# A change to a kernel

A Trainium2 kernel in raw Bass. Each change is traced through the code before it is run; then its result is given, and at the end why.

## The inputs

The reference program's inputs, by name, type and shape:

~~~text
x: float32 [3125, 96]
src: int32 [103125]
dst: int32 [103125]
edge_attr_32: float32 [103125, 32]
L0_gnn_W: float32 [3, 96, 96]
L0_gnn_att_src: float32 [3, 4, 24]
L0_gnn_att_dst: float32 [3, 4, 24]
L0_gnn_bias: float32 [3, 96]
L1_gnn_W1: float32 [96, 96]
L1_gnn_b1: float32 [96]
L1_gnn_W2: float32 [96, 96]
L1_gnn_b2: float32 [96]
L1_gnn_gamma: float32 [96]
L1_gnn_beta: float32 [96]
L1_gnn_eps: float32 [1]
L2_gnn_qW: float32 [96, 96]
L2_gnn_kW: float32 [96, 96]
L2_gnn_vW: float32 [96, 96]
L3_gnn_We: float32 [32, 96]
L3_gnn_be: float32 [96]
L3_gnn_W1: float32 [96, 96]
L3_gnn_b1: float32 [96]
L3_gnn_W2: float32 [96, 96]
L3_gnn_b2: float32 [96]
L3_gnn_gamma: float32 [96]
L3_gnn_beta: float32 [96]
~~~

## The kernel

This version passes the check below. Parts that the changes do not touch are left out, as marked.

~~~python
import math
import concourse.bass as bass
from concourse import mybir
from contextlib import ExitStack, nullcontext
N, D, E, ED, HEADS, LAYERS = 3125, 96, 103125, 32, 4, 3
DH = D // HEADS
P = 128
NT = -(-N // P)
NP = NT * P
NFULL = N // P
NREST = N - NFULL * P
ET = -(-E // P)
EREST = E - (P - 1) * ET
G = 13
# ... lines 15 to 19 left out
VW = 32
# ... lines 21 to 25 left out
TB = 16
GROUP_ROWS = TB * P
SORTED_TILES = -(-(ET + NT) // TB) * TB
SORTED_GROUPS = SORTED_TILES // TB
# ... lines 30 to 32 left out
BANK_BLOCKS = 5
# ... lines 34 to 41 left out
f32, bf16, i32, u16 = mybir.dt.float32, mybir.dt.bfloat16, mybir.dt.int32, mybir.dt.uint16
# ... lines 43 to 48 left out
    def __init__(self, eng, sem, base=0):
        self.eng, self.sem, self.base, self.n = eng, sem, base, 0
# ... lines 51 to 57 left out
def held(eng, turn, sem, value):
    if not isinstance(value, int) or value > 0:
        eng.wait_ge(sem, value)
        eng.sem_inc(turn, 1)
# ... lines 62 to 65 left out
def program(nc, a, out):
    ctx = ExitStack()
    with ctx:
        sb = lambda n, s, d=f32: ctx.enter_context(nc.sbuf_tensor(n, s, d))
# ... lines 70 to 77 left out
        ident = sb("ident", [P, P])
        y = sb("y", [P, NT, D])
        with ExitStack() as c2:
# ... lines 81 to 86 left out
            def project(layer, cur):
                with ExitStack() as c3:
                    xT = c3.enter_context(nc.sbuf_tensor(f"xT{layer}", [D, NP], f32))
                    gat_project(nc, a, layer, cur, ident, xT, hx, wext, arow, att)
                    source_rows(nc, f"sr{layer}", xT, wext, src_row)
# ... lines 92 to 123 left out
def begin(nc, a, x, ident, wext, arow, counts, edges, project):
    ctx = ExitStack()
    with ctx:
        ctx.enter_context(nc.cleanup_on_exit())
        sb = lambda n, s, d=f32: ctx.enter_context(nc.sbuf_tensor("pl" + n, s, d))
        sem = lambda n: nc.alloc_semaphore("st" + n)
# ... lines 130 to 134 left out
        earlier, before, ones = (sb(n, [P, P], bf16) for n in ("earlier", "before", "ones"))
# ... lines 136 to 140 left out
        same = sb("same", [P, G, P], bf16)
# ... lines 142 to 160 left out
        members_made, counted, hist_kept, summed, base_made, base_stored, rank_ready, rank_used, slots_made, stored = (
            sem(n) for n in ("members_made", "counted", "hist_kept", "summed", "base_made", "base_stored", "rank_ready", "rank_used", "slots_made", "stored"))
# ... lines 163 to 167 left out
        with nc.Block() as block:
            @block.sync
            def _(sp):
# ... lines 171 to 175 left out
                for ap, t in ((a["src"], src_i), (a["dst"], dst_i)):
                    for lo, hi in ((0, 112), (112, P - 1)):
                        sp.dma_start(t[lo:hi, :], ap[lo * ET:hi * ET].rearrange("(p t) -> p t", t=ET)).then_inc(loaded, 16)
# ... lines 179 to 198 left out
                sp.dma_start(edges["column"][:, :].rearrange("(p c) o -> p (c o)", p=P), column_i[:]).then_inc(stored, 16)
# ... lines 200 to 203 left out
                sp.wait_ge(rows_cleared, 16 * SORTED_GROUPS)
            @block.gpsimd
            def _(pool):
                nc.gpsimd.memset(ident[:], 0.0).then_inc(const_made, 1)
# ... lines 208 to 218 left out
            def _(dve):
# ... lines 220 to 228 left out
                nc.vector.memset(unused_row[:, :, ED:ED + 1], -1.0).then_inc(row_made, 1)
# ... lines 230 to 238 left out
            def _(pool):
                pool.wait_ge(zeroed, 16 * len(counts) * (ZEROS + 1))
                for t in range(ET):
# ... lines 242 to 246 left out
                    nc.gpsimd.indirect_dma_start(counts[t % 2][:, :], bass.IndirectOffsetOnAxis(ap=cell_slot[:, g % 2, j:j + 1], axis=0),
                                                 cell_add[:, g % 2, j:j + 1], None, compute_op=ALU.add).then_inc(added[t % 2], 16)
# ... lines 249 to 251 left out
            def _(pe):
# ... lines 253 to 268 left out
                def prefix():
# ... lines 270 to 276 left out
                    last.then_inc(summed, 1)
# ... lines 278 to 295 left out
            def _(dve):
# ... lines 297 to 302 left out
                nc.vector.scalar_tensor_tensor(cell[:], cell[:], float(NP), slot_f[:], ALU.mult, ALU.add).then_inc(cells_made, 1)
                dve.wait_ge(cells_made, 1)
                def count(g):
# ... lines 306 to 308 left out
                    nc.vector.tensor_tensor(same[:], rows[:, 0:G * P].rearrange("p (t c) -> p t c", c=P),
                                            key.unsqueeze(2).to_broadcast([P, G, P]), ALU.is_equal).then_inc(rows_free, 1)
# ... lines 311 to 324 left out
                def members():
# ... lines 326 to 332 left out
                    nc.vector.tensor_tensor(member[:], block_f[:].unsqueeze(2).to_broadcast([P, ET, NT]), block_id[:].unsqueeze(1).to_broadcast([P, ET, NT]),
                                            ALU.is_equal).then_inc(members_made, 1)
# ... lines 335 to 340 left out
                def bases():
                    dve.wait_ge(summed, 1)
# ... lines 343 to 351 left out
                    nc.vector.scalar_tensor_tensor(base[:], first_tile[:].unsqueeze(1).to_broadcast([P, T_CHUNKS, NT]), float(P),
                                                   psB[:, 0:T_CHUNKS * NT].rearrange("p (c b) -> p c b", b=NT), ALU.mult, ALU.add).then_inc(base_made, 1)
# ... lines 354 to 370 left out
                for g in range(NG):
# ... lines 372 to 380 left out
                    if g == RANKS_AT + len(pieces):
# ... lines 382 to 386 left out
                        nc.vector.tensor_tensor(block_i[:], block_i[:], part_i[:], ALU.add).then_inc(slots_made, 1)
def transpose_and_project(nc, tag, cur, ident, xT, project=None, outer=None, entry=None):
    ctx = ExitStack()
    with ctx:
        if outer is None:
            ctx.enter_context(nc.cleanup_on_exit())
        sb = lambda n, s, d=f32: ctx.enter_context(nc.sbuf_tensor(tag + n, s, d))
        sem = lambda n: nc.alloc_semaphore(tag + n)
# ... lines 395 to 398 left out
        with (nullcontext(outer) if outer else nc.Block()) as block:
            more = project(ctx, block, sem, sb) if project else None
            @block.tensor
            def _(pe):
# ... lines 403 to 410 left out
                if more:
                    weights, width, ready, keep = more
# ... lines 413 to 422 left out
            def _(act):
                for n, (t, k) in enumerate(groups):
                    act.wait_ge(turned, n + 1)
                    nc.scalar.activation(xT[:, t * P:(t + k) * P], psT[:, n % 2, 0:k * P], ACT.Copy).then_inc(evacuated, 1)
            if more:
                @block.vector
                def _(dve):
                    weights, width, ready, keep = more
# ... lines 431 to 433 left out
                    for n, (t, k) in enumerate(groups):
                        dve.wait_ge(projected, n + 1)
                        keep.group(psH[:, n % 2, 0:k * width].rearrange("p (t w) -> p t w", w=width), t, k).then_inc(kept, 1)
# ... lines 437 to 440 left out
def gat_project(nc, a, layer, cur, ident, xT, hx, wext, arow, att, outer=None, entry=None):
    WE = D + 2 * HEADS
    def project(ctx, block, sem, sb):
        prod = sb("prod", [D, 2, D])
        w_loaded, steps, weights_made = (sem(n) for n in ("w_loaded", "steps", "weights_made"))
        if layer:
            @block.sync
            def _(sp):
                load_gat_weights(sp, a, layer, wext, arow, w_loaded)
        def start(dve):
            if layer:
                dve.wait_ge(w_loaded, 48)
            step = Chain(dve, steps)
            for k in range(2):
                step(nc.vector.tensor_tensor(prod[:, k, :], wext[:, 0:D], arow[:, k, :], ALU.mult))
                nc.vector.reduce_sum(wext[:, D + k * HEADS:D + (k + 1) * HEADS], prod[:, k, :].rearrange("p (h c) -> p h c", c=DH),
                                     axis=AX.X).then_inc(weights_made, 1)
            nc.vector.memset(hx[:, :, :, VC:VW], 0.0)
            step(nc.vector.memset(hx[:, :, :, DH:VC], 1.0))
        def group(ps, t, k):
            for j in range(k):
                nc.vector.tensor_copy(hx[:, t + j, :, 0:DH], ps[:, j, 0:D].rearrange("p (h c) -> p h c", c=DH))
            return nc.vector.tensor_copy(att[:, t:t + k, :], ps[:, :, D:WE])
        return wext[:], WE, lambda pe: pe.wait_ge(weights_made, 2), Keep(start, group)
    return transpose_and_project(nc, f"gp{layer}", cur, ident, xT, project, outer, entry)
def make_tables(nc, a, ident, halves_rows, log_counts, edges):
    ctx = ExitStack()
    with ctx:
        ctx.enter_context(nc.cleanup_on_exit())
        sb = lambda n, s, d=f32: ctx.enter_context(nc.sbuf_tensor("mt" + n, s, d))
        sem = lambda n: nc.alloc_semaphore("mt" + n)
        RING = 3
# ... lines 473 to 478 left out
        loaded = [sem(f"loaded{k}") for k in range(RING)]
        logs_stored = [sem(f"logs_stored{k}") for k in range(OUTS)]
        tiny_made, summed, turned, log_made, logs_made = (sem(n) for n in ("tiny_made", "summed", "turned", "log_made", "logs_made"))
        pieces = [(j, k) for j in range(NB) for k in range(NB)]
        scatter, _ = edge_scatter(nc, ctx, a, edges, "mts", *TABLE_GROUPS)
        with nc.Block() as block:
# ... lines 485 to 489 left out
            def _(sp):
# ... lines 491 to 494 left out
                for n, (j, k) in enumerate(pieces):
                    if n >= RING:
                        sp.wait_ge(summed, n - RING + 1)
                    for w, part in enumerate(halves_rows):
                        sp.dma_start(half[:, n % RING, w], part[k * BW:(k + 1) * BW, j * BW:(j + 1) * BW].rearrange("(t p) c -> p t c", p=P)).then_inc(loaded[n % RING], 16)
# ... lines 500 to 507 left out
            def _(pe):
                for n in range(len(pieces)):
                    pe.wait_ge(summed, n + 1)
# ... lines 511 to 528 left out
            def _(dve):
                nc.vector.memset(tiny[:], TINY).then_inc(tiny_made, 1)
                def add_parts(n):
                    dve.wait_ge(loaded[n % RING], 32 * (n // RING + 1))
                    if n >= OUTS:
                        dve.wait_ge(turned, BT * (n - OUTS + 1))
                    nc.vector.tensor_tensor(cnt[:, n % OUTS], half[:, n % RING, 0], half[:, n % RING, 1], ALU.add).then_inc(summed, 1)
# ... lines 536 to 541 left out
def source_rows(nc, tag, xT, wext, src_row, outer=None, projected=None):
    ctx = ExitStack()
    with ctx:
        if outer is None:
            ctx.enter_context(nc.cleanup_on_exit())
        sem = lambda n: nc.alloc_semaphore(tag + n)
# ... lines 548 to 550 left out
        with (nullcontext(outer) if outer else nc.Block()) as block:
            @block.tensor
            def _(pe):
                if projected:
                    pe.wait_ge(*projected)
                for n, (h, c, m) in enumerate(chunks):
                    if n >= 4:
                        pe.wait_ge(row_kept, n - 3)
                    nc.tensor.matmul(ps[:, n % 4, 0:m], wext[:, D + h:D + h + 1].to_broadcast([D, P]), xT[:, c:c + m], start=True, stop=True).then_inc(row_ready, 1)
            @block.scalar
            def _(act):
                for n, (h, c, m) in enumerate(chunks):
                    act.wait_ge(row_ready, n + 1)
                    nc.scalar.activation(src_row[:, h, c:c + m], ps[:, n % 4, 0:m], ACT.Copy, scale=1.0 - SLOPE).then_inc(row_kept, 1)
    return row_kept, len(chunks)
def edge_scatter(nc, ctx, a, edges, tag, first, last):
    sb = lambda n, s, d=f32: ctx.enter_context(nc.sbuf_tensor(tag + n, s, d))
    sem = lambda n: nc.alloc_semaphore(tag + n)
    STAGES = 2
# ... lines 570 to 572 left out
    feat = sb("feat", [P, STAGES, G, ED])
# ... lines 574 to 577 left out
    def steps(pool):
        pool.dma_start(slot[:], edges["slot"][:, first * G:last * G]).then_inc(tables_loaded, 16)
        pool.dma_start(ends[:], edges["ends"][:, first * G:last * G, :]).then_inc(tables_loaded, 16)
        nc.gpsimd.memset(feat[:], 0.0).then_inc(feat_cleared, 1)
# ... lines 582 to 586 left out
        def load(i):
# ... lines 588 to 591 left out
            pool.dma_start(rows[0:P - 1, :], most[:, g * G * ED:(g + 1) * G * ED]).then_inc(feat_loaded[k], 16)
            n = min(G, EREST - g * G)
            if n > 0:
                pool.dma_start(rows[P - 1:P, 0:n * ED], rest[:, g * G * ED:(g * G + n) * ED]).then_inc(feat_loaded[k], 16)
        load(0)
        pool.wait_ge(tables_loaded, 32)
        for i in range(count):
# ... lines 599 to 604 left out
            nc.gpsimd.tensor_copy(stage[:, k, :, 0:ED], feat[:, k, :, :]).then_inc(staged, 1)
            nc.gpsimd.tensor_copy(stage[:, k, :, ED:RW], ends[:, i * G:(i + 1) * G, :]).then_inc(staged, 1)
# ... lines 607 to 614 left out
def gat_attend(nc, a, layer, ident, hx, att, src_row, log_counts, y, edges):
    ctx = ExitStack()
    tag = f"ga{layer}"
    with ctx:
        ctx.enter_context(nc.cleanup_on_exit())
        sb = lambda n, s, d=f32: ctx.enter_context(nc.sbuf_tensor(tag + n, s, d))
        sem = lambda n: nc.alloc_semaphore(tag + n)
# ... lines 622 to 626 left out
        RUN_TILES = (9, 8, 8)
        RUN_FIRST = (0, 9, 17)
        RW_MAX = RUN_TILES[0] * P
        FOUR = P // VW
# ... lines 631 to 641 left out
        CHUNKS = len(RUN_TILES)
# ... lines 643 to 716 left out
        with nc.Block() as block:
            @block.sync
            def _(sp):
                sp.dma_start(bias[:], bcast_rows(a["L0_gnn_bias"][layer], P)).then_inc(bias_loaded, 16)
                for _, _, load in loads:
# ... lines 722 to 725 left out
                    else:
# ... lines 727 to 729 left out
                        row, first, width = (block_first[j] + q) * P, RUN_FIRST[c] * P, RUN_TILES[c] * P
                        sp.dma_start(mask[:, k, 0:width], log_counts[row:row + P, first:first + width]).then_inc(mask_loaded[k], 16)
            @block.gpsimd
            def _(pool):
                scattering = scatter(pool)
                def add_masks(r):
                    j, c, h = runs[r]
                    first, width = RUN_FIRST[c] * P, RUN_TILES[c] * P
                    for i, q in enumerate(added_tiles(j)):
                        row = (block_first[j] + q) * P
                        pool.wait_ge(clamped, add_count[r] + i + 1)
                        pool.dma_start(logit[:, r % L_BUFS, q, 0:width], log_counts[row:row + P, first:first + width], accum_op=ALU.add).then_inc(mask_added[r % L_BUFS], 16)
# ... lines 742 to 753 left out
            def _(dve):
                nc.vector.reduce_sum(fold[:], ident[:].rearrange("p (e c) -> p c e", c=VW), axis=AX.X).then_inc(fold_made, 1)
                nc.vector.tensor_scalar(src_fifth[:], att[:, :, 0:HEADS], SLOPE, None, ALU.mult)
                nc.vector.tensor_scalar(least[:], att[:, :, HEADS:2 * HEADS], -(1.0 - SLOPE), None, ALU.mult)
                nc.vector.tensor_scalar(dst_less[:], att[:, :, HEADS:2 * HEADS], -1.0 / (1.0 - SLOPE), None, ALU.add).then_inc(setup, 1)
                dve.wait_ge(setup, 1)
                def maximum(n):
# ... lines 761 to 766 left out
                    nc.vector.tensor_tensor_reduce(out=unused[:], in0=near[:, f, :], in1=src_row[:, h, f * HALF:(f + 1) * HALF], scale=1.0, scalar=LOWEST,
                                                   op0=ALU.add, op1=ALU.max, accum_out=top[:, q, h, f:f + 1]).then_inc(max_done, 1)
                def columns(j):
# ... lines 770 to 774 left out
                    step(nc.vector.scalar_tensor_tensor(col[:, 0, 0:nt, :], col[:, 0, 0:nt, :], 1.0 / (1.0 - SLOPE), dst_less[:, tiles, :], ALU.mult, ALU.add))
                    step(nc.vector.scalar_tensor_tensor(col[:, 1, 0:nt, :], col[:, 0, 0:nt, :], SLOPE, col[:, 0, 0:nt, :], ALU.mult, ALU.max))
                    step(nc.vector.tensor_tensor(dst_bias[:, j % 2, 0:nt, :], att[:, tiles, HEADS:2 * HEADS], col[:, 1, 0:nt, :], ALU.subtract))
                    step(nc.vector.tensor_tensor(low_bias[:, j % 2, 0:nt, :], dst_bias[:, j % 2, 0:nt, :], least[:, tiles, :], ALU.add))
                def clamp(r, q):
# ... lines 780 to 783 left out
                    nc.vector.tensor_scalar(logit[:, r % L_BUFS, q, 0:width], src_row[:, h, first:first + width], dst_bias[:, j % 2, q, h:h + 1],
                                            low_bias[:, j % 2, q, h:h + 1], ALU.add, ALU.max).then_inc(clamped, 1)
                def finish_logit(r, q):
# ... lines 787 to 790 left out
                    nc.vector.scalar_tensor_tensor(part, src_row[:, h, first:first + width], least[:, block_first[j] + q, h:h + 1], part, ALU.max, ALU.add).then_inc(logit_ready, 1)
                def output(j):
# ... lines 793 to 796 left out
                    step(nc.vector.tensor_scalar(rden[:, 0:nt, :], psT[:, 0:nt, :, DH], 1e-16, None, ALU.add))
                    step(nc.vector.reciprocal(rden[:, 0:nt, :], rden[:, 0:nt, :]))
                    step(nc.vector.tensor_tensor(yb.rearrange("p q (h c) -> p q h c", h=HEADS), psT[:, 0:nt, :, 0:DH],
                                                 rden[:, 0:nt, :].unsqueeze(3).to_broadcast([P, nt, HEADS, DH]), ALU.mult))
                    step(nc.vector.tensor_tensor(yb, yb, bias[:].unsqueeze(1).to_broadcast([P, nt, D]), ALU.add))
# ... lines 802 to 833 left out
            def _(act):
# ... lines 835 to 844 left out
                def keep_output(r):
# ... lines 846 to 849 left out
                    nc.scalar.activation(o_sb[:, h, 0:width], psO[:, h, 0:width], ACT.Copy).then_inc(o_kept, 1)
# ... lines 851 to 853 left out
                for u, (r, t) in enumerate(units):
                    j, c, h = runs[r]
                    if r + AHEAD < len(runs):
                        for at, q in zip(BIAS_AT, kept_tiles(runs[r + AHEAD][0])):
                            if t == at:
# ... lines 859 to 864 left out
                    if t == LAG + 1 and r and runs[r - 1][1] == CHUNKS - 1:
# ... lines 866 to 868 left out
            def _(pe):
# ... lines 870 to 877 left out
                def values(v):
# ... lines 879 to 886 left out
                    for w in range(v - t % FOUR, v + 1):
                        s = units[w][1]
                        row = (s % FOUR) * VW
                        last = nc.tensor.matmul(psO[row:row + VW, h, 0:width], hx[:, tile(r, s), h, :], prob[:, w % P_BUFS, 0:width],
                                                start=(c == 0 and s < FOUR), stop=(c == CHUNKS - 1 and s + FOUR >= RUN_TILES[c]),
                                                skip_group_check=True, tile_position=(0, row))
                    last.then_inc(prob_used, 1 + t % FOUR)
                for u in range(len(units) + LAG):
                    if u < len(units):
# ... lines 896 to 902 left out
                        for q in range(BLOCK_TILES[j]):
                            last = nc.tensor.transpose(psE[:, u % E_BUFS, q * P:(q + 1) * P], logit[:, r % L_BUFS, q, t * P:(t + 1) * P], ident[:])
# ... lines 905 to 910 left out
def layer_norm(nc, tag, x, y):
    ctx = ExitStack()
    with ctx:
        ctx.enter_context(nc.cleanup_on_exit())
        sb = lambda n, s, d=f32: ctx.enter_context(nc.sbuf_tensor(tag + n, s, d))
        sem = lambda n: nc.alloc_semaphore(tag + n)
        mean, var = sb("mean", [P, NT]), sb("var", [P, NT])
        steps, var_ready, std_ready = (sem(n) for n in ("steps", "var_ready", "std_ready"))
        with nc.Block() as block:
            @block.vector
            def _(dve):
                step = Chain(dve, steps)
                over = lambda t: t[:].unsqueeze(2).to_broadcast([P, NT, D])
                step(nc.vector.tensor_tensor(x[:], x[:], y[:], ALU.add))
# ... lines 925 to 929 left out
                nc.vector.tensor_scalar(var[:], var[:], 1.0 / D, LN_EPS, ALU.mult, ALU.add).then_inc(var_ready, 1)
# ... lines 931 to 937 left out
def gin_pool(nc, a, x, xT, halves_rows):
    ctx = ExitStack()
    with ctx:
        ctx.enter_context(nc.cleanup_on_exit())
        sb = lambda n, s, d=f32: ctx.enter_context(nc.sbuf_tensor("gin" + n, s, d))
        sem = lambda n: nc.alloc_semaphore("gin" + n)
        RING = 3
        half = sb("half", [P, RING, 2, BT, BW], u16)
        cnt = sb("cnt", [P, RING, BT, BW])
        eps = sb("eps", [D, 1])
        ps = ctx.enter_context(nc.psum_tensor("ginps", [D, 2, 2, 512], f32))
        loaded = [sem(f"loaded{k}") for k in range(RING)]
        eps_loaded, eps_made, summed, used, kept = (sem(n) for n in ("eps_loaded", "eps_made", "summed", "used", "kept"))
        pieces = [(j, k) for j in range(NB) for k in range(NB)]
        with nc.Block() as block:
            @block.sync
            def _(sp):
                sp.dma_start(eps[:], bcast_rows(a["L1_gnn_eps"], D)).then_inc(eps_loaded, 16)
                for n, (j, k) in enumerate(pieces):
                    if n >= RING:
                        sp.wait_ge(summed, n - RING + 1)
                    for w, part in enumerate(halves_rows):
                        sp.dma_start(half[:, n % RING, w], part[k * BW:(k + 1) * BW, j * BW:(j + 1) * BW].rearrange("(t p) c -> p t c", p=P)).then_inc(loaded[n % RING], 16)
            @block.tensor
            def _(pe):
                for n, (j, k) in enumerate(pieces):
                    if k == 0 and j >= 2:
                        pe.wait_ge(kept, j - 1)
                    pe.wait_ge(summed, n + 1)
                    for t in range(BT):
                        s = k * BT + t
                        for f in range(2):
                            last = nc.tensor.matmul(ps[:, j % 2, f, 0:HW], x[:, s, :], cnt[:, n % RING, t, f * HW:(f + 1) * HW], start=(s == 0), stop=(s == NT - 1))
                    last.then_inc(used, 1)
            @block.vector
            def _(dve):
                def add_parts(n):
                    dve.wait_ge(loaded[n % RING], 32 * (n // RING + 1))
                    if n >= RING:
                        dve.wait_ge(used, n - RING + 1)
                    nc.vector.tensor_tensor(cnt[:, n % RING], half[:, n % RING, 0], half[:, n % RING, 1], ALU.add).then_inc(summed, 1)
                def keep(j):
                    dve.wait_ge(used, NB * (j + 1))
                    block_T = xT[:, j * BW:(j + 1) * BW].rearrange("p (f c) -> p f c", f=2)
                    nc.vector.scalar_tensor_tensor(block_T, block_T, eps[:, 0:1], ps[:, j % 2, :, 0:HW], ALU.mult, ALU.add).then_inc(kept, 1)
                dve.wait_ge(eps_loaded, 16)
                nc.vector.tensor_scalar(eps[:], eps[:], 1.0, None, ALU.add).then_inc(eps_made, 1)
                dve.wait_ge(eps_made, 1)
                for n, (j, k) in enumerate(pieces):
                    add_parts(n)
                    if k == 2 and j:
                        keep(j - 1)
                keep(NB - 1)
def mlp_norm(nc, a, layer, ident, xT, y):
    ctx = ExitStack()
    with ctx:
        ctx.enter_context(nc.cleanup_on_exit())
        sb = lambda n, s, d=f32: ctx.enter_context(nc.sbuf_tensor(layer + n, s, d))
        sem = lambda n: nc.alloc_semaphore(layer + n)
# ... lines 997 to 1000 left out
        ps = [ctx.enter_context(nc.psum_tensor(f"{layer}ps{k}", [D, 2, 512], f32)) for k in range(2)]
        psY = ctx.enter_context(nc.psum_tensor(layer + "psY", [P, 2, 512], f32))
# ... lines 1003 to 1008 left out
        with nc.Block() as block:
            @block.sync
            def _(sp):
                for k in range(2):
                    sp.dma_start(w[:, k, :], a[f"{layer}_W{k + 1}"]).then_inc(loaded, 16)
                for k, name in enumerate(("b1", "b2", "gamma", "beta")):
                    sp.dma_start(vec[:, k:k + 1], a[f"{layer}_{name}"].unsqueeze(1)).then_inc(loaded, 16)
            @block.tensor
            def _(pe):
                pe.wait_ge(loaded, 96)
                for k, src in ((0, xT), (1, z1)):
                    for n, (c, m) in enumerate(chunks):
# ... lines 1021 to 1024 left out
                        nc.tensor.matmul(ps[k][:, n % 2, 0:m], w[:, k, :], src[:, c:c + m], start=True, stop=True).then_inc(multiplied[k], 1)
                pe.wait_ge(normed, 1)
                for n, (t, k) in enumerate(groups):
                    if n >= 2:
                        pe.wait_ge(kept, n - 1)
                    for j in range(k):
                        last = nc.tensor.transpose(psY[:, n % 2, j * D:(j + 1) * D], z1[:, (t + j) * P:(t + j + 1) * P], ident[0:D, 0:D])
                    last.then_inc(turned, 1)
            @block.scalar
            def _(act):
                act.wait_ge(loaded, 96)
                for k, dst, func in ((0, z1, ACT.Relu), (1, z2, ACT.Identity)):
# ... lines 1037 to 1042 left out
                nc.scalar.activation(z1[:], z2[:], ACT.Relu, bias=vec[:, 3:4], scale=stat[:, 3:4]).then_inc(normed, 1)
            @block.vector
            def _(dve):
# ... lines 1046 to 1052 left out
                nc.vector.tensor_scalar(stat[:, 1:2], stat[:, 1:2], 1.0 / N, BN_EPS, ALU.mult, ALU.add).then_inc(var_ready, 1)
# ... lines 1054 to 1059 left out
def value_project(nc, a, x, ident, xT, hx):
    def project(ctx, block, sem, sb):
        wv = sb("wv", [D, D])
        w_loaded, steps = sem("w_loaded"), sem("steps")
        @block.sync
        def _(sp):
            sp.dma_start(wv[:], a["L2_gnn_vW"]).then_inc(w_loaded, 16)
        def start(dve):
            nc.vector.memset(hx[:, :, :, DH + 1:VW], 0.0).then_inc(steps, 1)
            dve.wait_ge(steps, 1)
            nc.vector.memset(hx[:, :, :, DH:DH + 1], 1.0)
        def group(ps, t, k):
            for j in range(k):
                last = nc.vector.tensor_copy(hx[:, t + j, :, 0:DH], ps[:, j, :].rearrange("p (h c) -> p h c", c=DH))
            return last
        return wv[:], D, lambda pe: pe.wait_ge(w_loaded, 16), Keep(start, group)
    transpose_and_project(nc, "vp", x, ident, xT, project)
def project_heads(nc, a, xT, heads_T):
    ctx = ExitStack()
    with ctx:
        ctx.enter_context(nc.cleanup_on_exit())
        sb = lambda n, s, d=f32: ctx.enter_context(nc.sbuf_tensor("ph" + n, s, d))
        sem = lambda n: nc.alloc_semaphore("ph" + n)
        weights = sb("weights", [D, 2, HEADS, VW])
        ps = ctx.enter_context(nc.psum_tensor("phps", [P, 4, 512], f32))
        w_cleared, w_loaded, projected, kept_k, kept_q = (sem(n) for n in ("w_cleared", "w_loaded", "projected", "kept_k", "kept_q"))
        jobs = [(w, c, min(512, NP - c)) for c in range(0, NP, 512) for w in range(2)]
        with nc.Block() as block:
# ... lines 1088 to 1100 left out
            def _(act):
                for n, (w, c, m) in enumerate(jobs):
                    if w == 0:
                        act.wait_ge(projected, n + 1)
                        nc.scalar.activation(heads_T["k"][:, c:c + m], ps[:, n % 4, 0:m], ACT.Copy).then_inc(kept_k, 1)
# ... lines 1106 to 1112 left out
def dot_attend(nc, a, x, ident, xT, hx, log_counts, y, edges):
    value_project(nc, a, x, ident, xT, hx)
    ctx = ExitStack()
    with ctx:
        sb = lambda n, s, d=f32: ctx.enter_context(nc.sbuf_tensor("dot" + n, s, d))
# ... lines 1118 to 1120 left out
        sem = lambda n: nc.alloc_semaphore("dot" + n)
        RING = 3
# ... lines 1123 to 1125 left out
        logs = sb("logs", [P, RING, BT, BW])
# ... lines 1127 to 1131 left out
        psS = ctx.enter_context(nc.psum_tensor("dotpsS", [P, S_BUFS, 2, 512], f32))
        psO = ctx.enter_context(nc.psum_tensor("dotpsO", [P, 2, 512], f32))
        logs_loaded = [sem(f"logs_loaded{k}") for k in range(RING)]
# ... lines 1135 to 1145 left out
        place = {turn: n for n, turn in enumerate(turns_of)}
        score_count = {}
        for turn in turns_of:
            if turn[0] == "score":
                score_count[turn] = len(score_count) + 1
# ... lines 1151 to 1158 left out
        scatter, _ = edge_scatter(nc, ctx, a, edges, "dots", *DOT_GROUPS)
        with nc.Block() as block:
# ... lines 1161 to 1165 left out
            def _(sp):
                for j in range(NB):
                    for k in range(BT):
                        n = j * BT + k
                        if n >= RING:
                            sp.wait_ge(cnt_made, (n - RING + 1) * BT)
                        sp.dma_start(logs[:, n % RING, :, :],
                                     log_counts[k * BW:(k + 1) * BW, j * BW:(j + 1) * BW].rearrange("(t p) c -> p t c", p=P)
                                     ).then_inc(logs_loaded[n % RING], 16)
            @block.tensor
            def _(pe):
                def scores(t):
                    j, s = divmod(t, NT)
# ... lines 1179 to 1188 left out
                def values(t):
                    s = t % NT
                    pe.wait_ge(prob_ready, 2 * (t + 1))
                    for f in range(2):
                        for h in range(HEADS):
                            last = nc.tensor.matmul(psO[h * VW:(h + 1) * VW, f, 0:HW], hx[:, s, h, :], work[:, t % W_BUFS, h, f * HW:(f + 1) * HW],
                                                    start=(s == 0), stop=(s == NT - 1), skip_group_check=True, tile_position=(0, h * VW))
                    last.then_inc(prob_used, 1)
                def turn_output(j):
# ... lines 1198 to 1200 left out
                    for q in range(BT):
                        last = nc.tensor.transpose(flat(n)[:, q * P:(q + 1) * P], o_sb[:, q * P:(q + 1) * P], ident[:])
# ... lines 1203 to 1212 left out
            def _(act):
                def keep_output(j):
                    act.wait_ge(prob_used, (j + 1) * NT)
                    nc.scalar.activation(o_sb[:].rearrange("p (f c) -> p f c", f=2), psO[:, :, 0:HW], ACT.Copy).then_inc(o_kept, 1)
                act.wait_ge(one_made, 1)
                for t in range(TILES):
                    n = t // BT
                    act.wait_ge(logs_loaded[n % RING], 16 * (n // RING + 1))
                    if t >= C_BUFS:
                        act.wait_ge(prob_ready, 2 * (t - C_BUFS + 1))
                    nc.scalar.activation(cnt[:, t % C_BUFS, :], logs[:, n % RING, t % BT, :], ACT.Exp, bias=less_one[:, 0:1]).then_inc(cnt_made, 1)
# ... lines 1224 to 1234 left out
            def _(dve):
                def output(j):
                    dve.wait_ge(o_turned, j + 1)
                    step = Chain(dve, out_steps, j * OUT)
                    o = flat(place["output", j]).rearrange("p (q h c) -> p q h c", h=HEADS, c=VW)
                    yb = y[:, j * BT:(j + 1) * BT, :]
                    step(nc.vector.tensor_scalar(rden[:], o[:, :, :, DH], 1e-8, None, ALU.add))
                    step(nc.vector.reciprocal(rden[:], rden[:]))
                    for h in range(HEADS):
                        last = nc.vector.tensor_tensor(yb[:, :, h * DH:(h + 1) * DH], o[:, :, h, 0:DH],
                                                       rden[:, :, h:h + 1].to_broadcast([P, BT, DH]), ALU.mult)
                    step(last)
                    step(nc.vector.tensor_tensor(yb, yb, x[:, j * BT:(j + 1) * BT, :], ALU.add))
                nc.vector.memset(less_one[:], -1.0).then_inc(one_made, 1)
                for t in range(TILES):
                    dve.wait_ge(cnt_made, t + 1)
                    for f in range(2):
                        part = 2 * t + f
                        cols = slice(f * HW, (f + 1) * HW)
                        dve.wait_ge(exp_ready, 2 * part + 2)
                        w = work[:, t % W_BUFS, :, cols]
                        nc.vector.tensor_scalar(w, w, EXP_LOW, EXP_HIGH, ALU.max, ALU.min).then_inc(clipped, 1)
                        dve.wait_ge(clipped, part + 1)
                        nc.vector.tensor_tensor(w, w, cnt[:, t % C_BUFS, cols].unsqueeze(1).to_broadcast([P, HEADS, HW]), ALU.mult).then_inc(prob_ready, 1)
                    if t >= NT and t % NT == OUT_AFTER:
                        output(t // NT - 1)
                output(NB - 1)
def edge_messages(nc, a, x, y, xtab, ident, edges):
    ctx = ExitStack()
    with ctx:
# ... lines 1265 to 1271 stand in the diff
        BANKS = NT // BANK_BLOCKS
        xe = sb("xe", [P, NT, D])
        be = sb("be", [P, D])
        we = sb("we", [P, CT, D])
        zero = sb("zero", [P, 512], bf16)
        local_id = sb("local_id", [P, P])
# ... lines 1278 to 1296 stand in the diff
        with nc.Block() as block:
            @block.sync
            def _(sp):
                sp.dma_start(be[:], bcast_rows(a["L3_gnn_be"], P)).then_inc(be_loaded, 16)
                sp.dma_start(column[:], edges["column"][0:SORTED_TILES, :].rearrange("t o -> o t")).then_inc(column_loaded, 16)
                sp.wait_ge(we_cleared, 1)
                for k in range(CT):
                    sp.dma_start(we[k * ED:(k + 1) * ED, k, :], a["L3_gnn_We"]).then_inc(we_loaded, 16)
                for g in range(SORTED_GROUPS):
                    if g >= ROWS:
                        sp.wait_ge(src_ready, g - ROWS + 1)
                        sp.wait_ge(same_ready, (g - ROWS + 1) * NCH)
                        sp.wait_ge(feat_packed, g - ROWS + 1)
                    sp.dma_start(row[:, g % ROWS, :, :].rearrange("p k w -> p (k w)"), sorted_groups[g]).then_inc(row_loaded[g % ROWS], 16)
            @block.gpsimd
            def _(pool):
# ... lines 1313 to 1323 stand in the diff
            @block.scalar
            def _(act):
                act.wait_ge(xe_made, 1)
                act.dma_start(xtab[:, :].rearrange("(t p) d -> p t d", p=P), xe[:]).then_inc(x_stored, 16)
                def pack(g):
                    act.wait_ge(row_loaded[g % ROWS], 16 * (g // ROWS + 1))
# ... lines 1330 to 1348 stand in the diff
                nc.vector.memset(we[:], 0.0).then_inc(we_cleared, 1)
                dve.wait_ge(be_loaded, 16)
# ... lines 1351 to 1376 stand in the diff
                    nc.vector.tensor_tensor(y[:, lo:lo + BANK_BLOCKS, :].rearrange("p t d -> p (t d)"), ps_a[:, k, 0:BANK_BLOCKS * D],
                                            x[:, lo:lo + BANK_BLOCKS, :].rearrange("p t d -> p (t d)"), ALU.add)
            @block.tensor
            def _(pe):
                pe.wait_ge(zero_made, 1)
                for k in range(BANKS):
# ... lines 1383 to 1412 stand in the diff
        def _(sp):
            sp.dma_start(out[0:NFULL * P, :].rearrange("(t p) d -> p t d", p=P), x[:, 0:NFULL, :]).then_inc(stored, 16)
            sp.dma_start(out[NFULL * P:N, :], x[0:NREST, NFULL, :]).then_inc(stored, 16)
            sp.wait_ge(stored, 32)
_INS = ['x', 'src', 'dst', 'edge_attr_32', 'L0_gnn_W', 'L0_gnn_att_src', 'L0_gnn_att_dst', 'L0_gnn_bias',
        'L1_gnn_W1', 'L1_gnn_b1', 'L1_gnn_W2', 'L1_gnn_b2', 'L1_gnn_gamma', 'L1_gnn_beta', 'L1_gnn_eps',
        'L2_gnn_qW', 'L2_gnn_kW', 'L2_gnn_vW', 'L3_gnn_We', 'L3_gnn_be', 'L3_gnn_W1', 'L3_gnn_b1',
        'L3_gnn_W2', 'L3_gnn_b2', 'L3_gnn_gamma', 'L3_gnn_beta']
def kernel(**inputs):
    import numpy as _np
    import concourse.bacc as _bacc
    from concourse import mybir as _mybir
    from concourse.bass_utils import run_bass_kernel_spmd as _run
    nc = _bacc.Bacc("TRN2", target_bir_lowering=False, num_devices=1)
    arrays, args = {}, {}
    for name in _INS:
        a = _np.ascontiguousarray(inputs[name])
        arrays[f"in_{name}_dram"] = a
        args[name] = nc.dram_tensor(f"in_{name}_dram", a.shape, _mybir.dt.from_np(a.dtype), kind="ExternalInput").ap()
    out = nc.dram_tensor("out_dram", (N, D), _mybir.dt.float32, kind="ExternalOutput").ap()
    program(nc, args, out)
    r = _run(nc, [arrays], core_ids=[0])
    return r.results[0]["out_dram"]
~~~

## The check

Each version is built for the chip and then run in the instruction-level simulator with its race detector on. The run must end, and the outputs must be finite and agree with the reference within bounds. A version can fail by a data race, a semaphore race, a deadlock, NaN or inf, wrong values, a read of memory that it has not written, or a refusal by the build. The simulator fills memory that was never written with NaN and refuses most reads of bytes that still belong to an earlier tile.

## Change 1, to the kernel above

~~~diff
--- before.py
+++ after.py
@@ -1265,7 +1265,9 @@
         ctx.enter_context(nc.cleanup_on_exit())
         sb = lambda n, s, d=f32: ctx.enter_context(nc.sbuf_tensor("em" + n, s, d))
         sem = lambda n: nc.alloc_semaphore("em" + n)
-        ROWS = 3
+        ROWS = 6
+        XG = 4
+        RING = 4
         CT = 4
         NCH = TB // CT
         CHUNKS = SORTED_GROUPS * NCH
@@ -1278,19 +1280,19 @@
         column = sb("column", [1, SORTED_TILES], i32)
         row = sb("row", [P, ROWS, TB, RW])
         feat = sb("feat", [P, 2, TB, ED])
-        src = sb("src", [P, 2, TB], i32)
-        featT = sb("featT", [P, 2, P])
-        xg = sb("xg", [P, 2, TB, D])
-        msg = sb("msg", [P, 2, CT, D])
-        same = sb("same", [P, 2, CT, P])
-        ps_f = ctx.enter_context(nc.psum_tensor("emps_f", [P, 512], f32))
+        src = sb("src", [P, XG, TB], i32)
+        featT = sb("featT", [P, RING, P])
+        xg = sb("xg", [P, XG, TB, D])
+        msg = sb("msg", [P, RING, CT, D])
+        same = sb("same", [P, RING, CT, P])
+        ps_f = ctx.enter_context(nc.psum_tensor("emps_f", [P, RING, P], f32))
         ps_m = ctx.enter_context(nc.psum_tensor("emps_m", [P, 2, 512], f32))
         ps_a = ctx.enter_context(nc.psum_tensor("emps_a", [P, BANKS, 512], f32))
         flat_a = ps_a[:, :, :].rearrange("p k c -> p (k c)")
         be_loaded, xe_made, x_stored, we_cleared, we_loaded, column_loaded, zero_made, id_made = (
             sem(n) for n in ("be_loaded", "xe_made", "x_stored", "we_cleared", "we_loaded", "column_loaded", "zero_made", "id_made"))
         row_loaded = [sem(f"row_loaded{k}") for k in range(ROWS)]
-        gathered = [[sem(f"gathered{h}_{c}") for c in range(NCH)] for h in range(2)]
+        gathered = [[sem(f"gathered{h}_{c}") for c in range(NCH)] for h in range(XG)]
         src_ready, feat_packed, feat_turned, feat_kept, pre_ready, raw_ready, msg_ready, same_ready, summed = (
             sem(n) for n in ("src_ready", "feat_packed", "feat_turned", "feat_kept", "pre_ready", "raw_ready", "msg_ready", "same_ready", "summed"))
         sorted_groups = edges["sorted"][:, :].rearrange("(g p k) w -> g p (k w)", p=P, k=TB)
@@ -1313,11 +1315,11 @@
                 nc.gpsimd.iota(local_id[:], pattern=[[1, P]], base=0, channel_multiplier=0, allow_small_or_imprecise_dtypes=True).then_inc(id_made, 1)
                 pool.wait_ge(x_stored, 16)
                 for g in range(SORTED_GROUPS):
-                    h = g % 2
+                    h = g % XG
                     pool.wait_ge(src_ready, g + 1)
                     for c in range(NCH):
-                        if g >= 2:
-                            pool.wait_ge(raw_ready, (g - 2) * NCH + c + 1)
+                        if g >= XG:
+                            pool.wait_ge(raw_ready, (g - XG) * NCH + c + 1)
                         for t in range(c * CT, (c + 1) * CT):
                             nc.gpsimd.indirect_dma_start(xg[:, h, t, :], None, xtab[:, :],
                                                          bass.IndirectOffsetOnAxis(ap=src[:, h, t:t + 1], axis=0)).then_inc(gathered[h][c], 16)
@@ -1330,19 +1332,23 @@
                     if g >= 2:
                         act.wait_ge(feat_turned, (g - 1) * NCH)
                     nc.scalar.activation(feat[:, g % 2, :, :], row[:, g % ROWS, :, 0:ED], ACT.Copy).then_inc(feat_packed, 1)
+                def keep(v):
+                    act.wait_ge(feat_turned, v + 1)
+                    if v >= RING:
+                        act.wait_ge(pre_ready, v - RING + 1)
+                    nc.scalar.activation(featT[:, v % RING, :], ps_f[:, v % RING, :], ACT.Copy).then_inc(feat_kept, 1)
                 pack(0)
-                for v in range(CHUNKS + 1):
+                pack(1)
+                keep(0)
+                keep(1)
+                for v in range(CHUNKS):
                     g, c = divmod(v, NCH)
-                    if c == 1 and g + 1 < SORTED_GROUPS:
+                    if c == 1 and 1 <= g and g + 1 < SORTED_GROUPS:
                         pack(g + 1)
-                    if v < CHUNKS:
-                        act.wait_ge(feat_turned, v + 1)
-                        if v >= 2:
-                            act.wait_ge(pre_ready, v - 1)
-                        nc.scalar.activation(featT[:, v % 2, :], ps_f[:, 0:P], ACT.Copy).then_inc(feat_kept, 1)
-                    if v:
-                        act.wait_ge(raw_ready, v)
-                        nc.scalar.activation(msg[:, (v - 1) % 2, :, :], msg[:, (v - 1) % 2, :, :], ACT.Relu).then_inc(msg_ready, 1)
+                    if v + 2 < CHUNKS:
+                        keep(v + 2)
+                    act.wait_ge(raw_ready, v + 1)
+                    nc.scalar.activation(msg[:, v % RING, :, :], msg[:, v % RING, :, :], ACT.Relu).then_inc(msg_ready, 1)
             @block.vector
             def _(dve):
                 nc.vector.memset(zero[:], 0.0).then_inc(zero_made, 1)
@@ -1351,26 +1357,33 @@
                 nc.vector.tensor_tensor(xe[:], x[:], be[:].unsqueeze(1).to_broadcast([P, NT, D]), ALU.add).then_inc(xe_made, 1)
                 def sources(g):
                     dve.wait_ge(row_loaded[g % ROWS], 16 * (g // ROWS + 1))
-                    if g >= 2:
+                    if g >= XG:
                         for c in range(NCH):
-                            dve.wait_ge(gathered[g % 2][c], 16 * CT * (g // 2))
-                    nc.vector.tensor_copy(src[:, g % 2, :], row[:, g % ROWS, :, ED + 1]).then_inc(src_ready, 1)
-                sources(0)
-                sources(1)
+                            dve.wait_ge(gathered[g % XG][c], 16 * CT * (g // XG))
+                    nc.vector.tensor_copy(src[:, g % XG, :], row[:, g % ROWS, :, ED + 1]).then_inc(src_ready, 1)
+                def one_hot(v):
+                    g, c = divmod(v, NCH)
+                    lo = c * CT
+                    if v >= RING:
+                        dve.wait_ge(summed, v - RING + 1)
+                    nc.vector.tensor_tensor(same[:, v % RING, :, :], local_id[:].unsqueeze(1).to_broadcast([P, CT, P]),
+                                            row[:, g % ROWS, lo:lo + CT, ED:ED + 1].to_broadcast([P, CT, P]), ALU.is_equal).then_inc(same_ready, 1)
+                for g in range(XG):
+                    sources(g)
                 dve.wait_ge(id_made, 1)
+                one_hot(0)
+                one_hot(1)
                 for v in range(CHUNKS):
                     g, c = divmod(v, NCH)
                     lo = c * CT
-                    if v >= 2:
-                        dve.wait_ge(summed, v - 1)
-                    nc.vector.tensor_tensor(same[:, v % 2, :, :], local_id[:].unsqueeze(1).to_broadcast([P, CT, P]),
-                                            row[:, g % ROWS, lo:lo + CT, ED:ED + 1].to_broadcast([P, CT, P]), ALU.is_equal).then_inc(same_ready, 1)
                     dve.wait_ge(pre_ready, v + 1)
-                    dve.wait_ge(gathered[g % 2][c], 16 * CT * (g // 2 + 1))
-                    nc.vector.tensor_tensor(msg[:, v % 2, :, :].rearrange("p t d -> p (t d)"), ps_m[:, v % 2, 0:CT * D],
-                                            xg[:, g % 2, lo:lo + CT, :].rearrange("p t d -> p (t d)"), ALU.add).then_inc(raw_ready, 1)
-                    if c == NCH - 1 and g + 2 < SORTED_GROUPS:
-                        sources(g + 2)
+                    dve.wait_ge(gathered[g % XG][c], 16 * CT * (g // XG + 1))
+                    nc.vector.tensor_tensor(msg[:, v % RING, :, :].rearrange("p t d -> p (t d)"), ps_m[:, v % 2, 0:CT * D],
+                                            xg[:, g % XG, lo:lo + CT, :].rearrange("p t d -> p (t d)"), ALU.add).then_inc(raw_ready, 1)
+                    if c == NCH - 1 and g + XG < SORTED_GROUPS:
+                        sources(g + XG)
+                    if v + 2 < CHUNKS:
+                        one_hot(v + 2)
                 dve.wait_ge(summed, CHUNKS)
                 for k in range(BANKS):
                     lo = k * BANK_BLOCKS
@@ -1383,30 +1396,40 @@
                     nc.tensor.matmul(ps_a[:, k, :], zero[:, 0:P], zero[:], start=True, stop=False, skip_group_check=True)
                 pe.wait_ge(column_loaded, 16)
                 pe.wait_ge(we_loaded, 16 * CT)
-                at = pe.alloc_register("at")
-                for v in range(CHUNKS + 1):
-                    if v < CHUNKS:
-                        g, c = divmod(v, NCH)
-                        if c == 0:
-                            pe.wait_ge(feat_packed, g + 1)
-                        if v:
-                            pe.wait_ge(feat_kept, v)
-                        nc.tensor.transpose(ps_f[:, 0:P], feat[:, g % 2, c * CT:(c + 1) * CT, :].rearrange("p t k -> p (t k)"), ident[:]).then_inc(feat_turned, 1)
-                        pe.wait_ge(feat_kept, v + 1)
-                        if v >= 2:
-                            pe.wait_ge(raw_ready, v - 1)
-                        nc.tensor.matmul(ps_m[:, v % 2, 0:CT * D], featT[:, v % 2, :], we[:].rearrange("p t d -> p (t d)"),
-                                         start=True, stop=True).then_inc(pre_ready, 1)
-                    if v:
-                        w = v - 1
-                        pe.wait_ge(same_ready, w + 1)
-                        pe.wait_ge(msg_ready, w + 1)
-                        for t in range(CT):
-                            pe.reg_load(at, column[0:1, w * CT + t:w * CT + t + 1])
-                            lo = pe.snap(at, min_val=0, max_val=(BANKS - 1) * 512 + (BANK_BLOCKS - 1) * D)
-                            last = nc.tensor.matmul(flat_a[:, bass.ds(lo, D)], same[:, w % 2, t, :], msg[:, w % 2, t, :],
-                                                    start=False, stop=(w == CHUNKS - 1 and t == CT - 1), skip_group_check=True)
-                        last.then_inc(summed, 1)
+                at = [pe.alloc_register(f"at{t}") for t in range(TB)]
+                def turn(v):
+                    g, c = divmod(v, NCH)
+                    if c == 0:
+                        pe.wait_ge(feat_packed, g + 1)
+                    if v >= RING:
+                        pe.wait_ge(feat_kept, v - RING + 1)
+                    nc.tensor.transpose(ps_f[:, v % RING, :], feat[:, g % 2, c * CT:(c + 1) * CT, :].rearrange("p t k -> p (t k)"), ident[:]).then_inc(feat_turned, 1)
+                def project(v):
+                    pe.wait_ge(feat_kept, v + 1)
+                    if v >= 2:
+                        pe.wait_ge(raw_ready, v - 1)
+                    nc.tensor.matmul(ps_m[:, v % 2, 0:CT * D], featT[:, v % RING, :], we[:].rearrange("p t d -> p (t d)"),
+                                     start=True, stop=True).then_inc(pre_ready, 1)
+                def add_up(v):
+                    g, c = divmod(v, NCH)
+                    if c == 0:
+                        pe.reg_load(at, column[0:1, g * TB:(g + 1) * TB])
+                    pe.wait_ge(same_ready, v + 1)
+                    pe.wait_ge(msg_ready, v + 1)
+                    for t in range(CT):
+                        lo = pe.snap(at[c * CT + t], min_val=0, max_val=(BANKS - 1) * 512 + (BANK_BLOCKS - 1) * D)
+                        last = nc.tensor.matmul(flat_a[:, bass.ds(lo, D)], same[:, v % RING, t, :], msg[:, v % RING, t, :],
+                                                start=False, stop=(v == CHUNKS - 1 and t == CT - 1), skip_group_check=True)
+                    last.then_inc(summed, 1)
+                turn(0)
+                turn(1)
+                project(0)
+                for v in range(CHUNKS):
+                    if v + 2 < CHUNKS:
+                        turn(v + 2)
+                    if v + 1 < CHUNKS:
+                        project(v + 1)
+                    add_up(v)
 def store(nc, x, out):
     with nc.semaphore("stored") as stored, nc.Block() as block:
         @block.sync
~~~

### Trace

**Step 1. The hunks, in order.**
- Constants: `ROWS` goes 3 to 6; `XG = 4` and `RING = 4` are new.
- Buffers: `src` and `xg` get 4 slots, and so do `featT`, `msg` and `same`. `ps_f` goes from `[P, 512]`, one slot used, to `[P, RING, P]`. `gathered` becomes 4 x 4 semaphores.
- Pool: gather slots go modulo `XG`, with the `raw_ready` wait moved back to match.
- Scalar engine: `keep(v)` runs two chunks ahead; `pack(0)` and `pack(1)` come first.
- Vector engine: `sources` runs four groups ahead and `one_hot` two chunks ahead.
- TensorE: `turn`, `project` and `add_up` form a pipeline; 16 registers are loaded once per group.

**Step 2. Sizes.** `ET` = ceil(103125/128) = 806 and `NT` = 25, so `SORTED_TILES` = 832, `SORTED_GROUPS` = 52, `NCH` = 4, `CHUNKS` = 208. In SBUF, `xg` is 4·16·96·4 = 24,576 bytes per partition, `same` 8,192, `msg` 6,144 and `featT` 2,048. With a `row` of about 13 KB (`RW` is not printed, at least 34), the growth is a few tens of KB against roughly 208 KiB, with `x`, `y` and `xe` at 9,600 bytes each. The whole is far from the limit as far as the printed lines show. In PSUM, `ps_f` is 4·128·4 = 2,048 bytes, exactly one bank; `ps_m` takes 2 and `ps_a` 25/5 = 5. All 8 banks are used and fit.

**Step 3. Row ring.** May row group 6 overwrite slot 0 too early? SP waits `src_ready` ≥ 1, `same_ready` ≥ 4 and `feat_packed` ≥ 1, which cover the three readers of group 0. `sources(g+4)` at the end of group g needs rows g+4, whose load needs only group g-2 consumed. For g = 2: row 6 needs group 0, whose `one_hot(3)` ran in trip 1. No cycle.

**Step 4. Gather ring.** Group 4 reuses `src` slot 0: `sources(4)` waits `gathered[0][c]` ≥ 64·1 for all four c, so the index reads are over. The pool waits `raw_ready` ≥ (4-4)·4+c+1 before rewriting `xg[:, 0]` chunk c. The vector engine waits 64·(g//4+1): for g = 4, 128. Increments for group 4 start only after `src_ready` ≥ 5, after the first 64 were observed. The last group, 51, uses slot 3 and value 64·13 = 832. Each wait can be met only by its own four DMAs.

**Step 5. `feat` slots.** `pack(2)` runs at v = 5 and waits `feat_turned` ≥ 4, so group 0 is turned before slot 0 is rewritten. `turn(8)` comes in TensorE trip 6 and waits `feat_packed` ≥ 3. `turn(3)` is in trip 1, before anything that needs `pack(2)`. `pack(51)` runs at v = 201. Closed by these counts.

**Step 6. SBUF rings by chunk.** `featT`: `keep(4)` waits `pre_ready` ≥ 1, hence `project(0)` is done. `same`: `one_hot(4)` waits `summed` ≥ 1. `msg`: the write of chunk 4 has no `summed` wait of its own, but the same queue has passed `one_hot(4)` in trip 2, whose `summed` ≥ 1 says `add_up(0)` finished. The Relu waits `raw_ready` ≥ v+1 and `add_up` waits `msg_ready` ≥ v+1. These are ordered.

**Step 7. Does the pipeline lock?** TensorE does `turn(0)`, `turn(1)`, then `project(0)` waiting `feat_kept` ≥ 1, given by `keep(0)`. Trip 0: `turn(2)`, `project(1)` (`feat_kept` ≥ 2, from `keep(1)`), `add_up(0)`, fed by `same_ready` 1 and `msg_ready` 1. A middle trip, v = 100: `project(101)` needs `feat_kept` 102, given in scalar trip 99 before its Relu, and `raw_ready` ≥ 100. Vector trip 99 needs only `pre_ready` 100 from TensorE trip 98, and `one_hot(101)` needs `summed` ≥ 98. At v = 207 neither `turn` nor `project` is issued. No cycle.

**Step 8. `ps_m`.** `project(v+1)` waits `raw_ready` ≥ v, so its reader of two chunks ago is done; each slot is a whole bank of 512 fp32. TensorE fills one bank while the vector engine reads the other.

**Step 9. Registers.** `reg_load(at, column[0:1, g*TB:(g+1)*TB])` hands 16 values to 16 registers once per group, at c = 0; `snap` is taken again for each tile. `column_loaded` was awaited earlier. Index c·4+t stays within 0..15. Whether `reg_load` takes a list is builder behaviour that no printed line decides; the shapes match, so no fault is charged here.

**Step 10. `ps_f`: can TensorE and the scalar engine be in its bank together?** All four slots sit in one 2 KiB bank and every slot spans all 128 partitions. The removed code had, before each transpose, `if v: pe.wait_ge(feat_kept, v)`, so the copy of v-1 out of the bank ended before the next write. That wait is replaced by `if v >= RING: pe.wait_ge(feat_kept, v - RING + 1)`, which protects only the bytes of one slot.

First trips: `turn(0)` increments `feat_turned` to 1, which releases `keep(0)` (`featT[:, 0]` from `ps_f[:, 0]`). `turn(1)` follows at once with no `feat_kept` wait and writes `ps_f[:, 1]`. Nothing orders `turn(1)` against `keep(0)`.

Middle: before `turn(v+2)`, TensorE has passed `project(v)`, which waited `feat_kept` ≥ v+1, so `keep(v)` is over. `keep(v+1)` is released by `feat_turned` ≥ v+2 from `turn(v+1)`, and no wait puts it before or after `turn(v+2)`. For v = 10, `keep(11)` reads bytes 1536..2047 of the bank while `turn(12)` writes 0..511: different bytes, same bank, same four quadrants.

The Trainium skill's page on PSUM says that a TensorE write and a scalar-engine access to one bank and quadrant at once raise a collision even at disjoint columns, that hardware does not arbitrate, and that guarding must be by bank and quadrant, not by address. So the pair is an unordered bank conflict, repeated through the run.

**Step 11. `ps_a`.** The final vector reads wait `summed` ≥ 208, after the last matmul. No conflict there.

**Step 12. Weighing.** The SBUF rings, gather counts and pipeline order close. The one open place is the four-slot `ps_f` bank, where the dropped `feat_kept` wait leaves transposes of chunk v+2 unordered with the copy of chunk v+1, starting with `turn(1)` against `keep(0)`. Byte ranges never overlap, so values would be right unless collisions are modelled; a detector that counts PSUM by bank would report it. The forecast is a race over that bank, with some doubt in case only bytes are compared.

Verdict before the run: it fails with a data race (chance of passing: 27 in 100).

### Result

The version failed with a data race.

~~~text
PsumBankConflict: PSUM bank conflict (core 0): Activation READ(emps_f) and the earlier PE WRITE(emps_f) both use PSUM bank 0, partitions 0-31, and nothing orders them: the earlier instruction is PE instruction #14226 and engine Activation is only synchronized with PE instructions through #14225.
Prior Instruction I-50143 :  PE Matmult out=[dt.float32@emps_f_set+128:[[512, 128], [1, 128]]] in=[dt.float32@ident_set:[[128, 128], [1, 128]], dt.float32@emfeat_set+128:[[1024, 128], [1, 128]]] start_tensor_calc=True stop_tensor_calc=True is_transpose=True tile_size=(128, 128) tile_position=(0, 0)  update:S[emfeat_turned]++1
Current Instruction I-47601 : ACT Activation wait:S[emfeat_turned]>=1 out=[dt.float32@emfeatT_set:[[512, 128], [1, 128]]] in=[dt.float32@emps_f_set:[[512, 128], [1, 128]], 0, 1, 0] func=ActivationFunctionType.Copy  update:S[emfeat_kept]++1
~~~

## Trying a fix

Step 10 found this. PE #14226, writing `emps_f_set+128`, is `turn(1)`; the Activation reading `emps_f_set` after `emfeat_turned` >= 1 is `keep(0)`, synchronized only through #14225. All eight banks are taken, so the slots stay in one bank and the fix makes each transpose wait for the preceding copy.

~~~diff
--- before.py
+++ after.py
@@ -1402,6 +1402,6 @@
                     if c == 0:
                         pe.wait_ge(feat_packed, g + 1)
-                    if v >= RING:
-                        pe.wait_ge(feat_kept, v - RING + 1)
+                    if v:
+                        pe.wait_ge(feat_kept, v)
                     nc.tensor.transpose(ps_f[:, v % RING, :], feat[:, g % 2, c * CT:(c + 1) * CT, :].rearrange("p t k -> p (t k)"), ident[:]).then_inc(feat_turned, 1)
                 def project(v):
~~~

With the wait, `turn(v)` follows `keep(v - 1)`, and `keep(v)` already waits for `turn(v)`, so the bank has one user at a time. The risk is a cycle: `turn(v + 2)` needs `keep(v + 1)`, issued in scalar trip v - 1 before its Relu and needing only earlier turns, projections and sums. That closes. `ps_m` and `ps_a` are ordered by bank. Doubt remains over list register loads and left-out lines. Chance of passing: 88 in 100.

The patched version passed the check.

The run confirms one copy or transpose in the bank at a time (not run on a chip). It cures the fault, giving up overlap only for `turn(1)` and `turn(2)`; from `turn(3)` on, `msg_ready` already gave the order. False in the forecast: "needing only earlier turns, projections and sums". The scalar queue also stands behind `row_loaded` and, through `raw_ready`, the gathers; `keep(1)` precedes the loop. Neither closes a cycle.

## Why change 1 failed

The deciding rule is the Trainium skill's PSUM page: access is guarded by bank and quadrant, not by address, so disjoint slots of one bank do not keep a TensorE write and a scalar read apart. Before the change `if v: pe.wait_ge(feat_kept, v)` ordered them. On a chip, a transpose and a copy that overlap in time in that bank raise a collision error, and the copy can read wrong data.

The trace in hindsight. The forecast of the trace was right. Step 10 decided it: it named `turn(1)` against `keep(0)` and the dropped `feat_kept` wait.

Two false steps. Step 7: "Vector trip 99 needs only `pre_ready` 100 from TensorE trip 98". Before its add, that trip also waits `gathered[0][3]` >= 16·4·7 = 448; the no-cycle finding stands. Step 10: "no wait puts it before or after `turn(v+2)`", with v = 10 as the example, and "repeated through the run", which step 12 takes over. From v = 1 on there is an order: `keep(v+1)` stands before the Relu of chunk v-1 in the scalar queue, that Relu brings `msg_ready` to v, and `add_up(v-1)` waits for it before TensorE reaches `turn(v+2)`. Only the start is open, `turn(1)` against `keep(0)` and `turn(2)` against `keep(1)`, which is enough for the failure.

Step 2 left the space total open with `RW` unprinted, and step 9 left the list form of `reg_load` open. The patched version keeps that call and the larger buffers and passes, so the build takes them. The doubt in step 12 whether the checker compares bytes or banks is settled: it compares banks.

To carry over. When a PSUM buffer is split into slots so that one engine can run ahead of another, count whether the slots share a 2 KiB bank; if they do in the same 32-partition quadrant, a per-slot wait alone is not enough, and any two accesses to that bank and quadrant by different engines must be ordered, one before the other, by this wait or by others.
